# Pacing of the embedding gathers on the GpSimd queue: timed fills instead of waits on matmul progress

A Trainium2 kernel in raw Bass, reviewed for correctness before it was run.

## The reference

~~~python
import numpy as np
import jax
import jax.numpy as jnp
def _softmax(x, axis=-1):
    return jax.nn.softmax(x, axis=axis)
def _gelu(x):
    return jax.nn.gelu(x, approximate=True)
def _silu(x):
    return jax.nn.silu(x)
def _sigmoid(x):
    return jax.nn.sigmoid(x)
def _layernorm(x, axis=-1, eps=1e-05):
    m = jnp.mean(x, axis=axis, keepdims=True)
    v = jnp.var(x, axis=axis, keepdims=True)
    return (x - m) / jnp.sqrt(v + eps)
def _scatter_add(tgt, idx, src, axis=0):
    return tgt.at[idx].add(src)
def _segment_sum(src, seg, n):
    return jax.ops.segment_sum(src, seg, n)
kernel_name = 'mk_dlrm_tower_d1_rec_r8_cc7332'
def setup_inputs(seed: int=0):
    np.random.seed(seed)
    _w = jnp.asarray
    def _rec_inputs():
        import jax
        import jax.numpy as jnp
        _tk = jax.random.key(seed)
        dense_ctx = jax.random.normal(jax.random.fold_in(_tk, 190), (512, 16), jnp.float32)
        ids = jnp.stack([jax.random.randint(jax.random.fold_in(_tk, 200 + f), (512,), 0, v, jnp.int32) for f, v in enumerate([125000, 1000, 12500, 1000, 1250, 12500, 12500, 1000, 12500, 125000, 1250, 1250, 12500, 1250, 1000, 1000, 1250, 125000, 12500, 1000, 1000, 1250, 1250, 12500, 12500, 1250, 1000, 1000, 1000, 1000, 1250, 1000])], axis=1)
        tbl_0 = 0.05 * jax.random.normal(jax.random.fold_in(_tk, 500 + 0), (125000, 64), jnp.float32)
        tbl_1 = 0.05 * jax.random.normal(jax.random.fold_in(_tk, 500 + 1), (1000, 64), jnp.float32)
        tbl_2 = 0.05 * jax.random.normal(jax.random.fold_in(_tk, 500 + 2), (12500, 64), jnp.float32)
        tbl_3 = 0.05 * jax.random.normal(jax.random.fold_in(_tk, 500 + 3), (1000, 64), jnp.float32)
        tbl_4 = 0.05 * jax.random.normal(jax.random.fold_in(_tk, 500 + 4), (1250, 64), jnp.float32)
        tbl_5 = 0.05 * jax.random.normal(jax.random.fold_in(_tk, 500 + 5), (12500, 64), jnp.float32)
        tbl_6 = 0.05 * jax.random.normal(jax.random.fold_in(_tk, 500 + 6), (12500, 64), jnp.float32)
        tbl_7 = 0.05 * jax.random.normal(jax.random.fold_in(_tk, 500 + 7), (1000, 64), jnp.float32)
        tbl_8 = 0.05 * jax.random.normal(jax.random.fold_in(_tk, 500 + 8), (12500, 64), jnp.float32)
        tbl_9 = 0.05 * jax.random.normal(jax.random.fold_in(_tk, 500 + 9), (125000, 64), jnp.float32)
        tbl_10 = 0.05 * jax.random.normal(jax.random.fold_in(_tk, 500 + 10), (1250, 64), jnp.float32)
        tbl_11 = 0.05 * jax.random.normal(jax.random.fold_in(_tk, 500 + 11), (1250, 64), jnp.float32)
        tbl_12 = 0.05 * jax.random.normal(jax.random.fold_in(_tk, 500 + 12), (12500, 64), jnp.float32)
        tbl_13 = 0.05 * jax.random.normal(jax.random.fold_in(_tk, 500 + 13), (1250, 64), jnp.float32)
        tbl_14 = 0.05 * jax.random.normal(jax.random.fold_in(_tk, 500 + 14), (1000, 64), jnp.float32)
        tbl_15 = 0.05 * jax.random.normal(jax.random.fold_in(_tk, 500 + 15), (1000, 64), jnp.float32)
        tbl_16 = 0.05 * jax.random.normal(jax.random.fold_in(_tk, 500 + 16), (1250, 64), jnp.float32)
        tbl_17 = 0.05 * jax.random.normal(jax.random.fold_in(_tk, 500 + 17), (125000, 64), jnp.float32)
        tbl_18 = 0.05 * jax.random.normal(jax.random.fold_in(_tk, 500 + 18), (12500, 64), jnp.float32)
        tbl_19 = 0.05 * jax.random.normal(jax.random.fold_in(_tk, 500 + 19), (1000, 64), jnp.float32)
        tbl_20 = 0.05 * jax.random.normal(jax.random.fold_in(_tk, 500 + 20), (1000, 64), jnp.float32)
        tbl_21 = 0.05 * jax.random.normal(jax.random.fold_in(_tk, 500 + 21), (1250, 64), jnp.float32)
        tbl_22 = 0.05 * jax.random.normal(jax.random.fold_in(_tk, 500 + 22), (1250, 64), jnp.float32)
        tbl_23 = 0.05 * jax.random.normal(jax.random.fold_in(_tk, 500 + 23), (12500, 64), jnp.float32)
        tbl_24 = 0.05 * jax.random.normal(jax.random.fold_in(_tk, 500 + 24), (12500, 64), jnp.float32)
        tbl_25 = 0.05 * jax.random.normal(jax.random.fold_in(_tk, 500 + 25), (1250, 64), jnp.float32)
        tbl_26 = 0.05 * jax.random.normal(jax.random.fold_in(_tk, 500 + 26), (1000, 64), jnp.float32)
        tbl_27 = 0.05 * jax.random.normal(jax.random.fold_in(_tk, 500 + 27), (1000, 64), jnp.float32)
        tbl_28 = 0.05 * jax.random.normal(jax.random.fold_in(_tk, 500 + 28), (1000, 64), jnp.float32)
        tbl_29 = 0.05 * jax.random.normal(jax.random.fold_in(_tk, 500 + 29), (1000, 64), jnp.float32)
        tbl_30 = 0.05 * jax.random.normal(jax.random.fold_in(_tk, 500 + 30), (1250, 64), jnp.float32)
        tbl_31 = 0.05 * jax.random.normal(jax.random.fold_in(_tk, 500 + 31), (1000, 64), jnp.float32)
        _rk = jax.random.fold_in(_tk, 7)
        W_top1 = 0.0441942 * jax.random.normal(jax.random.fold_in(_tk, 801), (512, 512), jnp.float32)
        W_top2 = 0.0441942 * jax.random.normal(jax.random.fold_in(_tk, 802), (512, 256), jnp.float32)
        W_top3 = 0.0625 * jax.random.normal(jax.random.fold_in(_tk, 803), (256, 1), jnp.float32)
        b_top1 = jnp.zeros((512,), jnp.float32)
        b_top2 = jnp.zeros((256,), jnp.float32)
        return (dense_ctx, ids, tbl_0, tbl_1, tbl_2, tbl_3, tbl_4, tbl_5, tbl_6, tbl_7, tbl_8, tbl_9, tbl_10, tbl_11, tbl_12, tbl_13, tbl_14, tbl_15, tbl_16, tbl_17, tbl_18, tbl_19, tbl_20, tbl_21, tbl_22, tbl_23, tbl_24, tbl_25, tbl_26, tbl_27, tbl_28, tbl_29, tbl_30, tbl_31, W_top1, b_top1, W_top2, b_top2, W_top3)
    dense_ctx, ids, tbl_0, tbl_1, tbl_2, tbl_3, tbl_4, tbl_5, tbl_6, tbl_7, tbl_8, tbl_9, tbl_10, tbl_11, tbl_12, tbl_13, tbl_14, tbl_15, tbl_16, tbl_17, tbl_18, tbl_19, tbl_20, tbl_21, tbl_22, tbl_23, tbl_24, tbl_25, tbl_26, tbl_27, tbl_28, tbl_29, tbl_30, tbl_31, W_top1, b_top1, W_top2, b_top2, W_top3 = _rec_inputs()
    def _L0_rec_setup():
        import jax, jax.numpy as jnp
        import numpy as np
        FIELDS = 32
        EMBED = 64
        BATCH = 1024
        PAIR = FIELDS * (FIELDS - 1) // 2
        def _pair_ids(fields):
            pairs = np.array([(i, j) for i in range(fields - 1) for j in range(i + 1, fields)], dtype=np.int32)
            return (jnp.asarray(pairs[:, 0]), jnp.asarray(pairs[:, 1]))
        key = jax.random.key(seed)
        k1, k2 = jax.random.split(key)
        inputs = jax.random.normal(k1, (BATCH, FIELDS, EMBED), dtype=jnp.float32)
        w = 0.05 * jax.random.normal(k2, (PAIR, EMBED, EMBED), dtype=jnp.float32)
        return {'inputs': inputs, 'w': w}
    _L0_rec_all = _L0_rec_setup()
    _L0_rec_in = {k: v for k, v in _L0_rec_all.items() if k in ('w',)}
    del _L0_rec_all
    return {'dense_ctx': dense_ctx, 'ids': ids, 'tbl_0': tbl_0, 'tbl_1': tbl_1, 'tbl_2': tbl_2, 'tbl_3': tbl_3, 'tbl_4': tbl_4, 'tbl_5': tbl_5, 'tbl_6': tbl_6, 'tbl_7': tbl_7, 'tbl_8': tbl_8, 'tbl_9': tbl_9, 'tbl_10': tbl_10, 'tbl_11': tbl_11, 'tbl_12': tbl_12, 'tbl_13': tbl_13, 'tbl_14': tbl_14, 'tbl_15': tbl_15, 'tbl_16': tbl_16, 'tbl_17': tbl_17, 'tbl_18': tbl_18, 'tbl_19': tbl_19, 'tbl_20': tbl_20, 'tbl_21': tbl_21, 'tbl_22': tbl_22, 'tbl_23': tbl_23, 'tbl_24': tbl_24, 'tbl_25': tbl_25, 'tbl_26': tbl_26, 'tbl_27': tbl_27, 'tbl_28': tbl_28, 'tbl_29': tbl_29, 'tbl_30': tbl_30, 'tbl_31': tbl_31, 'W_top1': W_top1, 'b_top1': b_top1, 'W_top2': W_top2, 'b_top2': b_top2, 'W_top3': W_top3, 'L0_rec_w': _L0_rec_in['w']}
def reference(dense_ctx, ids, tbl_0, tbl_1, tbl_2, tbl_3, tbl_4, tbl_5, tbl_6, tbl_7, tbl_8, tbl_9, tbl_10, tbl_11, tbl_12, tbl_13, tbl_14, tbl_15, tbl_16, tbl_17, tbl_18, tbl_19, tbl_20, tbl_21, tbl_22, tbl_23, tbl_24, tbl_25, tbl_26, tbl_27, tbl_28, tbl_29, tbl_30, tbl_31, W_top1, b_top1, W_top2, b_top2, W_top3, L0_rec_w):
    import jax
    import jax.numpy as jnp
    def _L0_rec_ref(inputs, w):
        import jax, jax.numpy as jnp
        import numpy as np
        FIELDS = 32
        EMBED = 64
        BATCH = 1024
        PAIR = FIELDS * (FIELDS - 1) // 2
        def _pair_ids(fields):
            pairs = np.array([(i, j) for i in range(fields - 1) for j in range(i + 1, fields)], dtype=np.int32)
            return (jnp.asarray(pairs[:, 0]), jnp.asarray(pairs[:, 1]))
        ids_x, ids_y = _pair_ids(FIELDS)
        p = inputs[:, ids_x, :]
        q = inputs[:, ids_y, :]
        pw = jnp.einsum('bpi,pij->bpj', p, w)
        out = jnp.einsum('bpj,bpj->bp', pw, q)
        return out
    e = jnp.stack([tbl_0[ids[:, 0]], tbl_1[ids[:, 1]], tbl_2[ids[:, 2]], tbl_3[ids[:, 3]], tbl_4[ids[:, 4]], tbl_5[ids[:, 5]], tbl_6[ids[:, 6]], tbl_7[ids[:, 7]], tbl_8[ids[:, 8]], tbl_9[ids[:, 9]], tbl_10[ids[:, 10]], tbl_11[ids[:, 11]], tbl_12[ids[:, 12]], tbl_13[ids[:, 13]], tbl_14[ids[:, 14]], tbl_15[ids[:, 15]], tbl_16[ids[:, 16]], tbl_17[ids[:, 17]], tbl_18[ids[:, 18]], tbl_19[ids[:, 19]], tbl_20[ids[:, 20]], tbl_21[ids[:, 21]], tbl_22[ids[:, 22]], tbl_23[ids[:, 23]], tbl_24[ids[:, 24]], tbl_25[ids[:, 25]], tbl_26[ids[:, 26]], tbl_27[ids[:, 27]], tbl_28[ids[:, 28]], tbl_29[ids[:, 29]], tbl_30[ids[:, 30]], tbl_31[ids[:, 31]]], axis=1)
    z = _L0_rec_ref(e, L0_rec_w)
    z = z.reshape(z.shape[0], -1)
    h = jnp.concatenate([z, dense_ctx], axis=1)
    h = jnp.maximum(h @ W_top1 + b_top1, 0.0)
    h = jnp.maximum(h @ W_top2 + b_top2, 0.0)
    y = h @ W_top3
    return y
_drawn_inputs = setup_inputs
def setup_inputs(seed=0):
    import zlib
    import numpy as np
    out = dict(_drawn_inputs(seed))
    spreads = {'b_top1': (0.0, 0.1), 'b_top2': (0.0, 0.1)}
    factors = {'tbl_0': 6.385,
     'tbl_1': 6.276,
     'tbl_2': 6.088,
     'tbl_3': 6.251,
     'tbl_4': 4.962,
     'tbl_5': 6.122,
     'tbl_6': 5.944,
     'tbl_7': 5.289,
     'tbl_8': 5.962,
     'tbl_9': 5.735,
     'tbl_10': 6.242,
     'tbl_11': 5.129,
     'tbl_12': 5.207,
     'tbl_13': 5.271,
     'tbl_14': 5.662,
     'tbl_15': 5.547,
     'tbl_16': 5.424,
     'tbl_17': 6.175,
     'tbl_18': 5.146,
     'tbl_19': 5.368,
     'tbl_20': 5.792,
     'tbl_21': 5.583,
     'tbl_22': 5.76,
     'tbl_23': 6.19,
     'tbl_24': 6.027,
     'tbl_25': 5.515,
     'tbl_26': 5.587,
     'tbl_27': 6.062,
     'tbl_28': 5.813,
     'tbl_29': 5.884,
     'tbl_30': 5.893,
     'tbl_31': 5.97}
    for name, (base, spread) in spreads.items():
        noise = np.random.default_rng([zlib.crc32(name.encode()), seed]).standard_normal(out[name].shape)
        drawn = base * np.exp(spread * noise) if base else spread * noise
        out[name] = jnp.asarray(drawn.astype(out[name].dtype))
    for name, factor in factors.items():
        out[name] = (out[name] * factor).astype(out[name].dtype)
    return out
~~~

## The kernel before

This version passed the check below.

~~~python
from contextlib import ExitStack
import numpy as np
import concourse.bass as bass
from concourse import mybir
F32 = mybir.dt.float32
I32 = mybir.dt.int32
U32 = mybir.dt.uint32
ALU = mybir.AluOpType
ACT = mybir.ActivationFunctionType
AXIS = mybir.AxisListType
P = 128
FIELDS = 32
EMB = 64
BATCH = 512
BCH = BATCH // P
DENSE = 16
H1, H2 = 512, 256
N1, N2 = H1 // P, H2 // P
KP = FIELDS // 2
UNITS = []
for _j in range(KP // 4):
    UNITS += [("four", _k, 4 * _m) for _k in range(4 * _j, 4 * _j + 4) for _m in range(_j)]
    UNITS += [("a", 4 * _j + 3, 4 * _j), ("b", 4 * _j + 3, 4 * _j)]
NU = len(UNITS)
NS = BCH * NU
TURNED = [3, 4, 5, 8, 9, 10, 11, 12, 18, 19, 21, 22, 24, 27, 28, 29]
SUMMED = [u for u in range(NU) if u not in TURNED]
NT, NA = len(TURNED), len(SUMMED)
ZCH = 4
ZA = 2
ZU = NA // ZA
Z_ORDER = [z for z in range(ZCH) if z != ZA - 1] + [ZA - 1]
assert NU == 32 and NT == 16 and all(UNITS[u][0] == "four" for u in TURNED)
assert ZCH * P == FIELDS * (FIELDS - 1) // 2 + DENSE
TURN_AT = [TURNED, [5, 6, 7, 8, 9, 14, 16, 17, 18, 19, 20, 21, 22, 23, 26, 29], [2, 6, 7, 8, 9, 10, 14, 16, 17, 22, 23, 24, 26, 27, 28, 30], [0, 5, 9, 10, 11, 13, 14, 15, 18, 19, 20, 22, 23, 24, 25, 26]]
ORDER = []
for _c in range(BCH):
    _b, _a = iter(TURNED), iter(SUMMED)
    ORDER += [next(_b) if _i in TURN_AT[_c] else next(_a) for _i in range(NU)]
STEP = {(_t // NU, _u): _t for _t, _u in enumerate(ORDER)}
ROWS = [[('act', 5), ('dve', 4), ('act', 11), ('dve', 8), ('act', 15), ('act', 15), ('act', 21), ('dve', 21), ('act', 23), ('act', 29), ('act', 32), ('dve', 29), ('dve', 31), ('act', 38), ('dve', 38), ('act', 38)],
        [('act', 41), ('dve', 39), ('act', 45), ('dve', 43), ('act', 50), ('dve', 49), ('dve', 52), ('act', 51), ('dve', 52), ('act', 54), ('act', 61), ('act', 62), ('act', 67), ('act', 71), ('act', 71), ('dve', 65)],
        [('dve', 71), ('act', 78), ('act', 83), ('act', 86), ('act', 86), ('act', 92), ('dve', 80), ('act', 98), ('dve', 88), ('dve', 91), ('dve', 91), ('dve', 91), ('pool', 31), ('pool', 31), ('act', 99), ('act', 100)],
        [('pool', None), ('dve', 104), ('act', 107), ('act', 110), ('pool', None), ('pool', None), ('act', 112), ('pool', None), ('act', 116), ('act', 120), ('pool', None), ('dve', 118), ('pool', None), ('dve', 122), ('act', 122), ('pool', None)]]
Z_LAST = 31
def step_a(a):
    return STEP[a // NA, SUMMED[a % NA]]
def step_b(b):
    return STEP[b // NT, TURNED[b % NT]]
def row_summer(b):
    return ROWS[b // NT][b % NT][0]
def rows_done(b, engine):
    return sum(row_summer(v) == engine for v in range(b + 1))
STREAMS_B = ((0, 3, 1, 0), (3, 0, 2, 3))
def slot_of(u, bank, slot):
    kind, k, m = UNITS[u]
    if kind == "four":
        return k, m + slot, False
    if kind == "a":
        return m + (slot + 3) % 4, m + slot, False
    x, y = STREAMS_B[bank][slot], bank + slot // 2 + slot % 2
    return m + x, m + y, x == y
def z_row(u, bank, slot, r):
    if u in TURNED:
        b = TURNED.index(u)
        return (ZA + b // 8) * P + b % 8 * 16 + 8 * bank + 2 * slot + r
    a = SUMMED.index(u)
    return a // ZU * P + 32 * (2 * bank + slot % 2) + 2 * (2 * (a % ZU) + slot // 2) + r
UR = 3
PR = 9
RB = 10
EC = 2
WU = 4
W_AT_ONCE = 2
XN = [1, 4, 4, 4]
GROUPS = [(c, k, XN[c]) for c in range(BCH) for k in range(0, KP, XN[c])]
NG = len(GROUPS)
X_AT = [[-1, -1, -1, -1, -1, 1, 2, 4, 6, 8, 9, 12, 13, 14, 16, 23],
        [27, 33, 39, 46],
        [58, 60, 70, 74],
        [83, 91, 99, 105]]
MLP_AT = [(7, 11, 20, 23, 30), (14, 16, 22, 29, 31), (14, 18, 22, 25, 27)]
USERS = [(at, "x", g) for g, at in enumerate(at for of_chunk in X_AT for at in of_chunk)]
USERS += [((c + 1) * NU + at, what, c) for c in range(BCH - 1) for what, at in zip(("z", "l1a", "l1b", "l2", "l3"), MLP_AT[c])]
USERS += [((BCH - 1) * NU + Z_LAST, "z", BCH - 1)] + [(NS, what, BCH - 1) for what in ("l1a", "l2", "l3")]
USERS.sort(key=lambda v: (v[0], v[1] != "x", v[2]))
TURNS = {t: [v[1:] for v in USERS if v[0] == t] for t in range(-1, NS)}
PLACE = {v[1:]: i for i, v in enumerate(USERS)}
GROUP_OF = {(c, k + i): g for g, (c, k, n) in enumerate(GROUPS) for i in range(n)}
SUMS_AT = ((1, 4, 5, 9, 21, 29, 31), (1, 6, 8, 10, 17, 22), (2, 7, 11, 12, 27), (5, 9, 14, 27, 28, 31))
SUMS_LATE = 2
def z_part(a):
    return a // NA + (a >= BCH * NA - ZU)
SUMS, _a = {}, 0
for _t in range(NS):
    if _t % NU in SUMS_AT[_t // NU]:
        SUMS[_t] = [a for a in range(_a, BCH * NA) if step_a(a) <= _t - SUMS_LATE and z_part(a) == z_part(_a)]
        _a += len(SUMS[_t])
SUMS[NS] = list(range(_a, BCH * NA))
Z_LATE = [2, 2, 1, 2]
Z_OUT = [Z_LATE[c] + min(t for t in SUMS if (c + 1) * NA - 1 in SUMS[t]) for c in range(BCH - 1)]
Z_EARLY = Z_LATE[-1] + min(t for t in SUMS if BCH * NA - ZU - 1 in SUMS[t])
def dlrm_tower(nc, tables, ids, w, dense, w1, b1, w2, b2, w3, ident, out):
    with ExitStack() as ctx:
        def sb(name, shape, dt=F32):
            return ctx.enter_context(nc.sbuf_tensor(name, shape, dt))
        def ps(name, shape):
            return ctx.enter_context(nc.psum_tensor(name, shape, F32))
        def sem(name):
            return ctx.enter_context(nc.semaphore(name))
        idx = sb("idx", [P, BCH, FIELDS], I32)
        identity = sb("identity", [P, P])
        emb = sb("emb", [P, EC, FIELDS, EMB])
        eT = sb("eT", [P, EC, KP, P])
        ws = sb("ws", [P, NU, 4, P])
        prod = sb("prod", [P, PR, 2, 4, P])
        turned = sb("turned", [P, RB, 2 * 4 * 2, EMB])
        zB = sb("zB", [P, 2, NT * 16])
        select = sb("select", [P, 64])
        zT = sb("zT", [P, ZCH, BATCH])
        w1s = sb("w1s", [P, ZCH, H1])
        w2s = sb("w2s", [P, N1, H2])
        w3s = sb("w3s", [P, N2])
        b1s = sb("b1s", [P, N1])
        b2s = sb("b2s", [P, N2])
        h1 = sb("h1", [P, N1, P])
        h2 = sb("h2", [P, N2, P])
        y = sb("y", [1, BATCH])
        pu = ps("pu", [P, UR, 2, 4, P])
        pt = ps("pt", [P, 4, P])
        pz = ps("pz", [P, ZA, P])
        s_idx = sem("idx_in")
        s_ident = sem("identity_in")
        s_emb = [sem(f"emb_in{i}") for i in range(BCH * KP)]
        s_w = [sem(f"w_in{i}") for i in range(NU // WU)]
        s_dense = sem("dense_in")
        s_mlp = sem("mlp_in")
        zeroed = sem("select_zeroed")
        selected = sem("select_ready")
        xt_ready = sem("transposed")
        zt_ready = sem("z_transposed")
        pt_read = sem("pt_read")
        rows_act = sem("rows_by_scalar")
        rows_dve = sem("rows_by_vector")
        halved = sem("halved_by_gpsimd")
        rows_pool = sem("rows_by_gpsimd")
        u_ready = sem("u_ready")
        mult_done = sem("mult_done")
        sum_done = sem("sum_done")
        z_out = sem("z_in_sbuf")
        h1_ready = sem("h1_ready")
        h1_dve = sem("h1_by_vector")
        h2_ready = sem("h2_ready")
        h2_dve = sem("h2_by_vector")
        y_ready = sem("y_ready")
        stored = sem("stored")
        block = ctx.enter_context(nc.Block())
        last = BCH - 1
        def cols(c):
            return slice(c * P, (c + 1) * P)
        def by_vector(c, n, of):
            return c == last and n >= of // 2
        def l1_out(c, n):
            if c < last or n == 0:
                return pt[:, n, :]
            return pu[:, (NS + 1) % UR, 0, 0, :] if n == 1 else pu[:, NS % UR, n - 2, 0, :]
        def l2_out(c, n):
            return pu[:, (NS + 1) % UR, 1, 0, :] if by_vector(c, n, N2) else pt[:, n, :]
        @block.sync
        def _(sp):
            sp.dma_start(idx[:], ids).then_inc(s_idx, 16)
            sp.dma_start(identity[:], ident).then_inc(s_ident, 16)
            for g in range(NU // WU):
                if g >= W_AT_ONCE:
                    sp.wait_ge(s_emb[2 * (g - W_AT_ONCE) + 1], 16 * 2)
                sp.dma_start(ws[:, g * WU:(g + 1) * WU, :, :].rearrange("p u s i -> p (u s i)"),
                             w[:, g * WU:(g + 1) * WU, :, :].rearrange("p u s i -> p (u s i)")).then_inc(s_w[g], 16)
            sp.wait_ge(s_emb[KP - 1], 16 * 2)
            sp.dma_start(zT[:, 0:ZA, :], dense).then_inc(s_dense, 16)
            sp.dma_start(w1s[:], w1).then_inc(s_mlp, 16)
            sp.dma_start(w2s[:], w2).then_inc(s_mlp, 16)
            sp.dma_start(w3s[:], w3).then_inc(s_mlp, 16)
            sp.dma_start(b1s[:], b1).then_inc(s_mlp, 16)
            sp.dma_start(b2s[:], b2).then_inc(s_mlp, 16)
            sp.wait_ge(pt_read, len(USERS))
            sp.dma_start(out, y[:]).then_inc(stored, 16)
            sp.wait_ge(stored, 16)
        @block.gpsimd
        def _(pool):
            def row_sums(b):
                pool.wait_ge(mult_done, step_b(b) + 1)
                if b >= 2 * NT:
                    pool.wait_ge(zt_ready, b // NT - 1)
                halves = rows_done(b - 1, "pool") * 5
                t = turned[:, b % RB, :, :]
                for i in range(5):
                    n = EMB >> i + 1
                    if i:
                        pool.wait_ge(halved, halves + i)
                    nc.gpsimd.tensor_tensor(t[:, :, 0:n], t[:, :, 0:n], t[:, :, n:2 * n], ALU.add).then_inc(halved, 1)
                pool.wait_ge(halved, halves + 5)
                z = zB[:, b // NT % 2, b % NT * 16:b % NT * 16 + 16]
                nc.gpsimd.tensor_tensor(z, t[:, :, 0], t[:, :, 1], ALU.add).then_inc(rows_pool, 1)
            pool.wait_ge(s_idx, 16)
            for c in range(BCH):
                for x in range(FIELDS):
                    if c:
                        pool.wait_ge(u_ready, (c - 1) * NU + x + 1)
                    if c >= EC and x == 0:
                        pool.wait_ge(mult_done, (c - EC + 1) * NU)
                    nc.gpsimd.indirect_dma_start(
                        out=emb[:, c % EC, x, :], out_offset=None, in_=tables[x],
                        in_offset=bass.IndirectOffsetOnAxis(ap=idx[:, c, x:x + 1].bitcast(U32), axis=0),
                    ).then_inc(s_emb[c * KP + x // 2], 16)
                    for b in range((c - 1) * NT, c * NT):
                        if c and ROWS[b // NT][b % NT] == ("pool", x):
                            row_sums(b)
            for b in range(last * NT, BCH * NT):
                if row_summer(b) == "pool":
                    row_sums(b)
        @block.scalar
        def _(act):
            def copy_x(g):
                c, k, n = GROUPS[g]
                act.wait_ge(xt_ready, g + 1)
                if c >= EC:
                    act.wait_ge(mult_done, (c - EC + 1) * NU)
                nc.scalar.copy(eT[:, c % EC, k:k + n, :], pt[:, 0:n, :]).then_inc(pt_read, 1)
            def row_sums(b, half):
                act.wait_ge(mult_done, step_b(b) + 1)
                if b >= 2 * NT:
                    act.wait_ge(zt_ready, b // NT - 1)
                for v in range(8 * half, 8 * half + 8):
                    t = turned[:, b % RB, v, :]
                    i = nc.scalar.activation(t, t, ACT.Copy, accum_out=zB[:, b // NT % 2, b % NT * 16 + v:b % NT * 16 + v + 1])
                if half:
                    i.then_inc(rows_act, 1)
            def copy_z(c):
                act.wait_ge(zt_ready, c + 1)
                nc.scalar.copy(zT[:, ZA:ZCH, cols(c)], pt[:, 0:ZCH - ZA, :]).then_inc(pt_read, 1)
            def layer1(c, half):
                act.wait_ge(h1_ready, 2 * c + half + 1)
                act.wait_ge(s_mlp, 16 * 5)
                if c:
                    act.wait_ge(h2_ready, c)
                for n in range(2 * half, 2 * half + 2):
                    i = nc.scalar.activation(h1[:, n, :], l1_out(c, n), ACT.Relu, bias=b1s[:, n:n + 1])
                i.then_inc(pt_read, 1)
            def layer2(c):
                act.wait_ge(h2_ready, c + 1)
                if c:
                    act.wait_ge(y_ready, c)
                for n in range(N2):
                    if not by_vector(c, n, N2):
                        i = nc.scalar.activation(h2[:, n, :], l2_out(c, n), ACT.Relu, bias=b2s[:, n:n + 1])
                i.then_inc(pt_read, 1)
            def layer3(c):
                act.wait_ge(y_ready, c + 1)
                nc.scalar.copy(y[:, cols(c)], pt[0:1, 0, :]).then_inc(pt_read, 1)
            def through_pt(what, v):
                if what == "x":
                    copy_x(v)
                elif what == "z":
                    copy_z(v)
                elif what == "l1a":
                    layer1(v, 0)
                elif what == "l1b":
                    layer1(v, 1)
                elif what == "l2":
                    layer2(v)
                else:
                    layer3(v)
            for t in range(-1, NS):
                for user in TURNS.get(t, ()):
                    through_pt(*user)
                for b in range(BCH * NT):
                    for half in range(2):
                        if row_summer(b) == "act" and t == min(ROWS[b // NT][b % NT][1], NS - NU + Z_LAST - 1):
                            row_sums(b, half)
            layer1(last, 0)
            layer2(last)
            layer3(last)
        @block.vector
        def _(dve):
            nc.vector.memset(select[:], 0.0).then_inc(zeroed, 1)
            dve.wait_ge(zeroed, 1)
            nc.vector.memset(select[0:EMB, 30:31], 1.0).then_inc(selected, 1)
            nc.vector.memset(select[EMB:P, 31:32], 1.0).then_inc(selected, 1)
            def multiply(t):
                c, i = t // NU, ORDER[t]
                kind, k, m = UNITS[i]
                u = pu[:, t % UR, :, :, :]
                dve.wait_ge(u_ready, t + 1)
                if i in TURNED:
                    b = c * NT + TURNED.index(i)
                    if b >= RB:
                        dve.wait_ge(rows_act, rows_done(b - RB, "act"))
                        dve.wait_ge(rows_dve, rows_done(b - RB, "dve"))
                        if rows_done(b - RB, "pool"):
                            dve.wait_ge(rows_pool, rows_done(b - RB, "pool"))
                    for f in range(m, m + 4):
                        dve.wait_ge(s_emb[c * KP + f], 16 * 2)
                    e = emb[:, c % EC:c % EC + 1, 2 * m:2 * m + 8, :].rearrange("p o f i -> p o (f i)").broadcast_to([P, 2, 4 * P])
                    nc.vector.tensor_tensor(turned[:, b % RB, :, :].rearrange("p (x f) i -> p x (f i)", x=2),
                                            u.rearrange("p x s i -> p x (s i)"), e, ALU.mult).then_inc(mult_done, 1)
                    return
                a = c * NA + SUMMED.index(i)
                p = prod[:, a % PR, :, :, :]
                dve.wait_ge(pt_read, PLACE["x", GROUP_OF[c, k]] + 1)
                if a >= PR:
                    dve.wait_ge(sum_done, a - PR + 1)
                if kind == "b":
                    e = eT[:, c % EC, m, :]
                    e = bass.AP(e.tensor, e.offset, [e.ap[0], [P, 2], [P, 2], [1, 2 * P]])
                    nc.vector.tensor_tensor(p.rearrange("p x (h s) b -> p x h (s b)", h=2),
                                            u.rearrange("p x (h s) b -> p x h (s b)", h=2), e, ALU.mult).then_inc(mult_done, 1)
                else:
                    e = eT[:, c % EC:c % EC + 1, m:m + 4, :].rearrange("p o s b -> p o (s b)").broadcast_to([P, 2, 4 * P])
                    nc.vector.tensor_tensor(p.rearrange("p x s b -> p x (s b)"), u.rearrange("p x s b -> p x (s b)"), e,
                                            ALU.mult).then_inc(mult_done, 1)
            def row_sums(b):
                dve.wait_ge(mult_done, step_b(b) + 1)
                if b >= 2 * NT:
                    dve.wait_ge(zt_ready, b // NT - 1)
                nc.vector.tensor_reduce(zB[:, b // NT % 2, b % NT * 16:b % NT * 16 + 16], turned[:, b % RB, :, :],
                                        axis=AXIS.X, op=ALU.add).then_inc(rows_dve, 1)
            def z_rows(c, z0, z1):
                dve.wait_ge(s_dense, 16)
                dve.wait_ge(sum_done, c * NA + z1 * ZU)
                nc.vector.tensor_tensor(zT[:, z0:z1, cols(c)], pz[:, z0:z1, :], zT[:, z0:z1, cols(c)],
                                        ALU.add).then_inc(z_out, 1)
            for t in range(NS):
                multiply(t)
                for b in range(BCH * NT):
                    if ROWS[b // NT][b % NT] == ("dve", t):
                        row_sums(b)
                if t in Z_OUT:
                    z_rows(Z_OUT.index(t), 0, ZA)
                if t == Z_EARLY:
                    z_rows(last, 0, ZA - 1)
            z_rows(last, ZA - 1, ZA)
            dve.wait_ge(h1_ready, 2 * BCH)
            for n in range(N1 // 2, N1):
                nc.vector.tensor_scalar(h1[:, n, :], l1_out(last, n), b1s[:, n:n + 1], 0.0, ALU.add,
                                        ALU.max).then_inc(h1_dve, 1)
            dve.wait_ge(h2_ready, BCH)
            for n in range(N2 // 2, N2):
                nc.vector.tensor_scalar(h2[:, n, :], l2_out(last, n), b2s[:, n:n + 1], 0.0, ALU.add,
                                        ALU.max).then_inc(h2_dve, 1)
        @block.tensor
        def _(pe):
            def pt_free(what, v):
                if PLACE[what, v]:
                    pe.wait_ge(pt_read, PLACE[what, v])
            def transpose_x(g):
                c, k, n = GROUPS[g]
                pt_free("x", g)
                for i in range(n):
                    pe.wait_ge(s_emb[c * KP + k + i], 16 * 2)
                    mm = nc.tensor.transpose(pt[:, i, :], emb[:, c % EC, 2 * (k + i):2 * (k + i) + 2, :].rearrange("p f e -> p (f e)"),
                                             identity[:])
                mm.then_inc(xt_ready, 1)
            def transpose_z(c):
                pt_free("z", c)
                pe.wait_ge(rows_act, rows_done(c * NT + NT - 1, "act"))
                pe.wait_ge(rows_dve, rows_done(c * NT + NT - 1, "dve"))
                if rows_done(c * NT + NT - 1, "pool"):
                    pe.wait_ge(rows_pool, rows_done(c * NT + NT - 1, "pool"))
                for i in range(ZCH - ZA):
                    mm = nc.tensor.transpose(pt[:, i, :], zB[:, c % 2, i * P:(i + 1) * P], identity[:])
                mm.then_inc(zt_ready, 1)
            def products(t):
                c, u = t // NU, ORDER[t]
                if c == 0:
                    pe.wait_ge(s_w[u // WU], 16)
                pe.wait_ge(pt_read, PLACE["x", GROUP_OF[c, UNITS[u][1]]] + 1)
                if t >= UR:
                    pe.wait_ge(mult_done, t - UR + 1)
                if u in TURNED:
                    for bank in range(2):
                        rows = slice(EMB * bank, EMB * (bank + 1))
                        i = nc.tensor.matmul(pu[:, t % UR, bank, :, :], eT[rows, c % EC, UNITS[u][1], :], ws[rows, u, :, :],
                                             start=True, stop=True)
                    i.then_inc(u_ready, 1)
                    return
                for slot in range(4):
                    for bank in range(2):
                        k = slot_of(u, bank, slot)[0]
                        rows = slice(EMB * bank, EMB * (bank + 1))
                        i = nc.tensor.matmul(pu[:, t % UR, bank, slot, :], ws[rows, u, slot, :], eT[rows, c % EC, k, :],
                                             start=True, stop=True)
                i.then_inc(u_ready, 1)
            def sums(a):
                c, i = divmod(a, NA)
                pe.wait_ge(mult_done, step_a(a) + 1)
                if i == 0 and c:
                    pe.wait_ge(z_out, c)
                if c == last and i == NA - ZU:
                    pe.wait_ge(z_out, BCH)
                for turn in range(2):
                    q = 2 * (i % ZU) + turn
                    for bank in range(2):
                        for v in range(2):
                            g = 2 * bank + v
                            mm = nc.tensor.matmul(pz[32 * g:32 * g + 32, i // ZU, :], select[:, 30 - 2 * q:62 - 2 * q],
                                                  prod[:, a % PR, bank, 2 * turn + v, :], start=(q == 0), stop=(q == 15))
                mm.then_inc(sum_done, 1)
            def layer1(c, ns, zs):
                for n in ns:
                    for z in zs:
                        i = nc.tensor.matmul(l1_out(c, n), w1s[:, z, n * P:(n + 1) * P], zT[:, z, cols(c)],
                                             start=(z == Z_ORDER[0]), stop=(z == Z_ORDER[-1]))
                    if z == Z_ORDER[-1] and n % 2:
                        i.then_inc(h1_ready, 1)
            def layer2(c):
                for n in range(N2):
                    for i in range(N1):
                        if by_vector(c, i, N1):
                            pe.wait_ge(h1_dve, i - 1)
                        else:
                            pe.wait_ge(pt_read, PLACE["l1a" if i < 2 else "l1b", c] + 1)
                        mm = nc.tensor.matmul(l2_out(c, n), w2s[:, i, n * P:(n + 1) * P], h1[:, i, :],
                                              start=(i == 0), stop=(i == N1 - 1))
                mm.then_inc(h2_ready, 1)
            def layer3(c):
                for i in range(N2):
                    if by_vector(c, i, N2):
                        pe.wait_ge(h2_dve, i)
                    else:
                        pe.wait_ge(pt_read, PLACE["l2", c] + 1)
                    mm = nc.tensor.matmul(pt[0:1, 0, :], w3s[:, i:i + 1], h2[:, i, :], start=(i == 0), stop=(i == N2 - 1))
                mm.then_inc(y_ready, 1)
            def through_pt(what, v):
                if what == "x":
                    transpose_x(v)
                elif what == "z":
                    transpose_z(v)
                elif what == "l1a":
                    pt_free("l1a", v)
                    pe.wait_ge(s_mlp, 16 * 5)
                    pe.wait_ge(z_out, v + 1)
                    layer1(v, (0, 1), Z_ORDER)
                elif what == "l1b":
                    pt_free("l1b", v)
                    layer1(v, (2, 3), Z_ORDER)
                elif what == "l2":
                    pt_free("l2", v)
                    layer2(v)
                else:
                    pt_free("l3", v)
                    layer3(v)
            pe.wait_ge(s_ident, 16)
            pe.wait_ge(selected, 2)
            for user in TURNS[-1]:
                through_pt(*user)
            for t in range(NS):
                products(t)
                for user in TURNS[t]:
                    through_pt(*user)
                for a in SUMS.get(t, ()):
                    sums(a)
            pe.wait_ge(z_out, BCH)
            pt_free("l1a", last)
            pe.wait_ge(mult_done, NS - 1)
            layer1(last, (0, 2, 3, 1), Z_ORDER[:-1])
            for a in SUMS[NS]:
                sums(a)
            pe.wait_ge(z_out, BCH + 1)
            layer1(last, range(N1), Z_ORDER[-1:])
            through_pt("l2", last)
            through_pt("l3", last)
def kernel(**inputs):
    import concourse.bacc as bacc
    from concourse.bass_utils import run_bass_kernel_spmd
    w = np.asarray(inputs["L0_rec_w"])
    pair = {}
    for i in range(FIELDS - 1):
        for j in range(i + 1, FIELDS):
            pair[i, j] = len(pair)
    w_blocks = np.zeros((2, EMB, NU, 4, 2, EMB), np.float32)
    rows = np.zeros(ZCH * P, np.int64)
    dense_rows = []
    for u in range(NU):
        for slot in range(4):
            for bank in range(2):
                k, m, same = slot_of(u, bank, slot)
                for r in range(2):
                    row = z_row(u, bank, slot, r)
                    if same and r == bank:
                        rows[row] = len(pair) + len(dense_rows)
                        dense_rows.append(row)
                        continue
                    x, y = 2 * k + bank, 2 * m + r
                    block = w[pair[min(x, y), max(x, y)]]
                    w_blocks[bank, :, u, slot, r, :] = block if x < y else block.T
                    rows[row] = pair[min(x, y), max(x, y)]
    w1 = np.asarray(inputs["W_top1"])[rows].reshape(ZCH, P, H1).transpose(1, 0, 2)
    dense = np.zeros((ZA * P, BATCH), np.float32)
    dense[dense_rows] = np.asarray(inputs["dense_ctx"]).T
    dense = dense.reshape(ZA, P, BATCH).transpose(1, 0, 2)
    arrays = {
        "ids": np.asarray(inputs["ids"]).reshape(BCH, P, FIELDS).transpose(1, 0, 2),
        "w": w_blocks.reshape(P, NU, 4, P),
        "dense": dense,
        "w1": w1,
        "b1": np.asarray(inputs["b_top1"]).reshape(N1, P).T,
        "w2": np.asarray(inputs["W_top2"]).reshape(N1, P, H2).transpose(1, 0, 2),
        "b2": np.asarray(inputs["b_top2"]).reshape(N2, P).T,
        "w3": np.asarray(inputs["W_top3"]).reshape(N2, P).T,
        "ident": np.eye(P, dtype=np.float32),
    }
    for f in range(FIELDS):
        arrays[f"tbl_{f}"] = np.asarray(inputs[f"tbl_{f}"])
    arrays = {f"in_{k}": np.ascontiguousarray(v) for k, v in arrays.items()}
    nc = bacc.Bacc("TRN2", target_bir_lowering=False, num_devices=1)
    aps = {k[3:]: nc.dram_tensor(k, v.shape, mybir.dt.from_np(v.dtype), kind="ExternalInput").ap()
           for k, v in arrays.items()}
    out = nc.dram_tensor("out_y", (BATCH, 1), F32, kind="ExternalOutput").ap()
    dlrm_tower(nc, [aps[f"tbl_{f}"] for f in range(FIELDS)], aps["ids"], aps["w"], aps["dense"],
               aps["w1"], aps["b1"], aps["w2"], aps["b2"], aps["w3"], aps["ident"],
               out.rearrange("b o -> o b"))
    r = run_bass_kernel_spmd(nc, [arrays], core_ids=[0])
    return r.results[0]["out_y"]
~~~

## The change

The gathers for chunks 1 to 3 no longer wait, field by field, for the previous chunk's products. Each gather from number 16 on is followed by a 256-column `memset` on GpSimd into a scratch tile. The fill spaces the gathers in time, so they run ahead without crowding the weight loads. Reuse of an `emb` slot stays guarded by the existing wait on `mult_done`.

~~~diff
--- before.py
+++ after.py
@@ -65,8 +65,10 @@
         b = TURNED.index(u)
         return (ZA + b // 8) * P + b % 8 * 16 + 8 * bank + 2 * slot + r
     a = SUMMED.index(u)
     return a // ZU * P + 32 * (2 * bank + slot % 2) + 2 * (2 * (a % ZU) + slot // 2) + r
+PAUSE = 256
+PAUSE_FROM = 16
 UR = 3
 PR = 9
 RB = 10
 EC = 2
@@ -125,8 +127,9 @@
         b2s = sb("b2s", [P, N2])
         h1 = sb("h1", [P, N1, P])
         h2 = sb("h2", [P, N2, P])
         y = sb("y", [1, BATCH])
+        pause = sb("pause", [P, PAUSE])
         pu = ps("pu", [P, UR, 2, 4, P])
         pt = ps("pt", [P, 4, P])
         pz = ps("pz", [P, ZA, P])
         s_idx = sem("idx_in")
@@ -203,16 +206,16 @@
                 nc.gpsimd.tensor_tensor(z, t[:, :, 0], t[:, :, 1], ALU.add).then_inc(rows_pool, 1)
             pool.wait_ge(s_idx, 16)
             for c in range(BCH):
                 for x in range(FIELDS):
-                    if c:
-                        pool.wait_ge(u_ready, (c - 1) * NU + x + 1)
                     if c >= EC and x == 0:
                         pool.wait_ge(mult_done, (c - EC + 1) * NU)
                     nc.gpsimd.indirect_dma_start(
                         out=emb[:, c % EC, x, :], out_offset=None, in_=tables[x],
                         in_offset=bass.IndirectOffsetOnAxis(ap=idx[:, c, x:x + 1].bitcast(U32), axis=0),
                     ).then_inc(s_emb[c * KP + x // 2], 16)
+                    if c * FIELDS + x >= PAUSE_FROM:
+                        nc.gpsimd.memset(pause[:], 0.0)
                     for b in range((c - 1) * NT, c * NT):
                         if c and ROWS[b // NT][b % NT] == ("pool", x):
                             row_sums(b)
             for b in range(last * NT, BCH * NT):
~~~

## The check

The check is the build for the chip, then a run in the instruction-level simulator with its race detector on. The run must end, and the outputs must be finite and agree with the reference within bounds. The ways it can end:

A. it passes
B. a data race: two accesses to the same memory (SBUF, PSUM or DRAM) that nothing orders, a PSUM bank conflict among them
C. a semaphore race: a wait that different increments can meet, or an increment or clear that is not ordered with a wait and can change what the wait sees
D. deadlock or hang: instructions wait on each other for ever, whether the build finds the cycle, the simulator stops, or the run times out
E. NaN or inf turns up in an output or on the way
F. wrong values: finite, but they differ from the reference by more than the check allows
G. a read of memory that was never written or still holds another tile's data, or an access out of bounds
H. the build refuses the kernel: no space, an operand or instruction that the hardware rules do not allow, or a check of the builder such as low-precision accumulation
I. the chip stops the program with an error

## The review, before the run

**What the removed wait protected.** `pool.wait_ge(u_ready, (c - 1) * NU + x + 1)` held each gather behind a product of the previous chunk.
- Chunk 1 fills `emb` slot 1 for the first time, so it has no earlier reader.
- Chunks 2 and 3 refill slots 0 and 1. They keep `pool.wait_ge(mult_done, (c - EC + 1) * NU)`, which is 32 and 64, at x == 0. Later fields follow it on the same queue.

**Does mult_done 32 cover every reader of chunk 0's `emb`?**
- The turned multiplies on Vector increment `mult_done` themselves.
- The TensorE transposes go through `xt_ready` to ScalarE's copy, then `pt_read`. `products` waits on `pt_read` for its own k, k = 15 included, before `u_ready` and the multiply. `X_AT[0]` ends at step 23, below 32.
- The old gathers' writes are covered because `transpose_x` waits for 32 on each `s_emb`.

The slot is safe, and chunk 3 repeats the argument with 64.

**Gather semaphores.** Each `s_emb[c * KP + x // 2]` gets two increments of 16 and is waited at 32. It is used once, with no reuse across chunks. Safe.

**Row sums on GpSimd.** `row_sums` has its own waits on `mult_done`, `zt_ready` and `halved`.
- Rows 44 and 45 still run at c = 3, x = 31. They need `zt_ready` 1 before overwriting `zB` slot 0.
- The `halved` totals count only row-sum steps, and the new memsets increment nothing. Safe.

**Deadlock.** Waits are only removed and the queue order is unchanged. The remaining waits need progress on earlier chunks, whose gathers are already issued. Up to 64 gathers can precede the first `mult_done` wait, against 32 unpaced ones before. Nothing in the code limits that.

**Space.** The SBUF tensors summed to about 205,088 bytes per partition, and `pause` adds 1,024, giving about 206,112. The Trainium skill, "SBUF — State Buffer", gives about 208 KiB usable (212,992 bytes). It fits. PSUM is untouched.

**Numerics and reads.** `pause` is never read, and no arithmetic changes. A `memset` of fp32 on GpSimd into SBUF is legal.

**The new tile.** `nc.gpsimd.memset(pause[:], 0.0)` runs for indices 16 to 127, so 112 times, always over the same [128, 256] bytes. It carries no `then_inc`.
- From x = 16 to x = 17 of chunk 0 the only instruction between two fills is an `indirect_dma_start`, with no wait. The same holds through chunk 1, and across the boundary from chunk 0 to chunk 1.
- The waits on `mult_done` at chunks 2 and 3 observe Vector's progress and not the completion of a fill.
- Only queue order separates write N from write N+1.

The Trainium skill, "GPSIMD Engine Reference", says that completion gates whatever waits on an instruction's semaphore and does not hold back the next Pool instruction. Each core does run its own partitions in order, so identical fills should be harmless on silicon, and the value is always zero. The check, however, has a race detector that may ask for an ordering edge.

The rest of the kernel treats one engine's own hazards as needing a semaphore:
- `nc.vector.memset(select[:], 0.0).then_inc(zeroed, 1)` is followed by `dve.wait_ge(zeroed, 1)` before Vector overwrites part of the same tile. That is the same hazard, write after write on one engine.
- Vector waits on `rows_dve` before overwriting `turned` slots that it read itself.
- GpSimd waits on `halved` between its own steps.

Outside TensorE's accumulating matmuls, the passing version shows no overlapping writes from one engine without a semaphore between them. That weighs towards a report on `pause` at its second fill. The doubt is whether the detector accepts in-order writes of one engine.

The least trusted place is the repeated `memset` of the single `pause` buffer.

Chances: A 0.38, B 0.55, C 0.01, D 0.02, E 0.005, F 0.01, G 0.005, H 0.015, I 0.005.

Forecast: B.

## The result

The version failed with a data race.

~~~text
RaceCondition: Single-core race (core 0)
WRITE(pause) without proper synchronization with prior op WRITE(pause) which is Pool instruction #22, but this WRITE is only synchronized with Pool instructions through #4.
Prior Instruction I-132 :  PL Memset out=[dt.float32@pause_set:[[256, 128], [1, 256]]] mode=Const constant=0 
Current Instruction I-136 :  PL Memset out=[dt.float32@pause_set:[[256, 128], [1, 256]]] mode=Const constant=0 
~~~

## The repair

A later version passed the same check. Against the failing version:

~~~diff
--- before.py
+++ after.py
@@ -157,6 +157,7 @@
         h2_dve = sem("h2_by_vector")
         y_ready = sem("y_ready")
         stored = sem("stored")
+        paused = sem("gpsimd_paused")
         block = ctx.enter_context(nc.Block())
         last = BCH - 1
         def cols(c):
@@ -205,6 +206,7 @@
                 z = zB[:, b // NT % 2, b % NT * 16:b % NT * 16 + 16]
                 nc.gpsimd.tensor_tensor(z, t[:, :, 0], t[:, :, 1], ALU.add).then_inc(rows_pool, 1)
             pool.wait_ge(s_idx, 16)
+            n = 0
             for c in range(BCH):
                 for x in range(FIELDS):
                     if c >= EC and x == 0:
@@ -214,7 +216,9 @@
                         in_offset=bass.IndirectOffsetOnAxis(ap=idx[:, c, x:x + 1].bitcast(U32), axis=0),
                     ).then_inc(s_emb[c * KP + x // 2], 16)
                     if c * FIELDS + x >= PAUSE_FROM:
-                        nc.gpsimd.memset(pause[:], 0.0)
+                        n += 1
+                        nc.gpsimd.memset(pause[:], 0.0).then_inc(paused, 1)
+                        pool.wait_ge(paused, n)
                     for b in range((c - 1) * NT, c * NT):
                         if c and ROWS[b // NT][b % NT] == ("pool", x):
                             row_sums(b)
~~~

## Which parts matter

Each of these was run through the same check:

- only the part of the repair at lines 160 to 160 (from `block = ctx.enter_context(nc.Block())`) of the failing version: failed with a data race, as before
- only the part of the repair at lines 208 to 208 (from `for c in range(BCH):`) of the failing version: failed with a data race, as before
- the repair without its part at lines 217 to 217 (from `nc.gpsimd.memset(pause[:], 0.0)`) of the failing version: failed with a data race, as before

## Why

**The fault.** The change adds one tile, `pause = sb("pause", [P, PAUSE])`, and one instruction that writes it: `nc.gpsimd.memset(pause[:], 0.0)`. The guard `if c * FIELDS + x >= PAUSE_FROM:` lets it run for indices 16 to 127, which is 112 fills. Each one writes the same [128, 256] fp32 bytes. None carries a `then_inc`, so no semaphore counts completed fills, and no wait that comes before a later fill observes an earlier one's completion.

**How the message comes about.** The first fill comes after the gather of c = 0, x = 16. The loop then issues the gather for x = 17 and the second fill. The `mult_done` wait needs `c >= EC`, and `row_sums` needs `c` nonzero. So no wait stands between these two fills, nor between later neighbours in chunk 0.

The detector did not accept queue order as an ordering of two Pool writes to the same bytes. It reports a WRITE(pause) against a prior WRITE(pause) that is Pool instruction #22, while the current write "is only synchronized with Pool instructions through #4". Both printed instructions are the `memset`, with the same output pattern.

**The deleted wait is not the cause.** `pool.wait_ge(u_ready, (c - 1) * NU + x + 1)` stood under `if c:`, so it never ran in chunk 0, where the fills at indices 16 to 31 already follow one another. It also counts TensorE's products, not Pool's fills. The repaired version leaves it out and passes, which also supports the claim that the gathers are guarded without it.

**What the repair does.** The new lines are `nc.gpsimd.memset(pause[:], 0.0).then_inc(paused, 1)` and `pool.wait_ge(paused, n)`, with `n += 1` before them. The increment is attached to the fill itself. The wait requires all n fills issued so far to have completed before the Pool queue moves on. The counts match: 112 increments of 1, and a last wait for 112.

The inner `n = EMB >> i + 1` does not disturb the count, because it is local to the nested function `row_sums`. The repair therefore supplies a real ordering edge and hides nothing.

**Which lines matter.** The semaphore declaration alone still raced, and so did `n = 0` alone. Both together, without the part at the fill, raced too. The part at the fill is therefore necessary, and the other two lines only supply the names it uses. No part of the repair is unrelated to the fault.

**What the evidence does not settle.**
- The message does not say which loop trips the two reported fills belong to, nor what Pool instruction #4 is.
- The increment without the wait, or the wait without the increment, was not run. By the code, the first adds no order, and the second would wait for a count that nothing raises.
- A separate scratch region for each fill would also avoid overlapping writes, but 112 of 1,024 bytes per partition is 114,688 bytes, far beyond what SBUF has left. Not run.

## On a chip

Most likely only the checker objects. The Trainium skill, "GPSIMD Engine Reference", says that each core serves its own 16 partitions of every instruction and starts the next one when its share is done, so a fill is overwritten partition by partition by the same core, with the same zeros. By the code nothing reads `pause`; no chip run is shown.

## The review in hindsight

The forecast was right. The deciding step was to look at what stands between two fills: "the only instruction between two fills is an `indirect_dma_start`, with no wait". The review joined that to the missing `then_inc` and to the code's own precedent, `nc.vector.memset(select[:], 0.0).then_inc(zeroed, 1)` followed by `dve.wait_ge(zeroed, 1)`, which is the same write-after-write hazard on one engine.

It also separated harm on silicon from what the detector asks for, and so did not let the harmless value of zero close the question. The chance of 0.38 left on a pass rested on whether the detector accepts queue order within one engine. The `zeroed` pair pointed to the answer but could not prove it, so the remaining doubt was fair.

The finding that the `emb` slots stay safe without the `u_ready` wait is supported by the repaired version, which passes with that wait still removed. No real flaw stands out.

## What to carry to other kernels

When a change adds an instruction only for its duration, check its output as for any other write: a scratch tile that nobody reads can still race with itself. In this check, queue order on GpSimd did not order two `memset` writes to the same bytes; attaching an increment to each write and waiting on it before the next did. Where one small buffer is written on every trip of a loop, count the instructions between consecutive writes and find the wait that observes the earlier one's completion.
